# A change to a kernel

A Trainium2 kernel in raw Bass. Each change is traced through the code before it is run; then its result is given, and at the end why.

## The inputs

From the reference program:

~~~python
kernel_name = 'mk_xattn_ffn_d1_seqx_r4_57e658'
~~~

The reference program's inputs, by name, type and shape:

~~~text
x: float32 [4, 512, 256]
ctx_1024: float32 [4, 1601, 256]
L0_xattn_Wq: float32 [256, 256]
L0_xattn_bq: float32 [256]
L0_xattn_Wk: float32 [256, 256]
L0_xattn_bk: float32 [256]
L0_xattn_Wv: float32 [256, 256]
L0_xattn_bv: float32 [256]
L0_xattn_Wo: float32 [256, 256]
L0_xattn_bo: float32 [256]
L0_ffn_gate_w: float32 [8, 256]
L0_ffn_w_up: float32 [8, 768, 256]
L0_ffn_w_down: float32 [8, 256, 384]
L0_ffn_sg_gate: float32 [384, 256]
L0_ffn_sg_up: float32 [384, 256]
L0_ffn_sg_down: float32 [256, 384]
~~~

## The kernel

This version passes the check below. Parts that the changes do not touch are left out, as marked.

~~~python
from contextlib import ExitStack
import concourse.bass as bass
from concourse import mybir
P = 128
F32 = mybir.dt.float32
F32R = mybir.dt.float32r
BF16 = mybir.dt.bfloat16
I32 = mybir.dt.int32
ALU = mybir.AluOpType
ACT = mybir.ActivationFunctionType
AX = mybir.AxisListType
NUM_HEADS = 16
# ... lines 13 to 15 left out
DMA = 16
def build(nc, x, ctxT, wqT, bq, wkT, bk, wvT, bv, woT, bo, gwT, wupT, wdnT, sgT, suT, sdT, out):
    B, S, D = x.shape
    H = NUM_HEADS
    DK = D // H
# ... lines 21 to 23 left out
    C = D // P
    QT = S // P
    N = B * S
    T = N // P
    E = gwT.shape[1]
    HALF = sgT.shape[1]
    M = HALF // P
    TOP_K = 2
    NT = (TOP_K * N + E * (P - 1)) // P
# ... lines 33 to 40 stand in the diff
    Q_PART = (0, 0, 1, 1, 0, 2)
    K_PART = (0, 1, 0, 1, 2, 0)
    ROWS = DK * len(Q_PART)
    assert S == 512 and D == 256 and H == 2 * HH and ROWS == 96
    with ExitStack() as ctx:
        def sb(name, shape, dt=F32):
# ... lines 47 to 53 stand in the diff
        pv_bank = Bk[:, 3, :]
        xs_all = sb("x_res", [P, T, D])
        with nc.sbuf_tensor("w_down", [P, M, E * D], F32) as wdn:
            pass
        wdn_lo = sb("w_down_lo", [P, M, E * D], F32R)
        wsg = sb("w_sg", [P, C, HALF])
        wsu = sb("w_su", [P, C, HALF])
        wsd = sb("w_sd", [P, M, D])
        gw = sb("gate_w", [P, C, E])
        ident = sb("ident", [P, P])
        identb = sb("identb", [P, P], BF16)
        maskb = sb("maskb", [P, P], BF16)
# ... lines 66 to 71 stand in the diff
        st_a = sb("st_a", [P, T])
        st_c = sb("st_c", [P, T])
        mean = sb("mean", [P, T])
        rstd = sb("rstd", [P, T])
        std = sb("std", [P, T])
        credit = sb("credit", [P, 2])
        KB = 256
        REGION = 140 * KB
        with nc.sbuf_tensor("attention", [P, REGION], F32) as attention:
            pass
        MOE = 39 * KB
        with nc.sbuf_tensor("e_hT_hi", [P, 2, M, P], F32R) as e_hT_hi, \
                nc.sbuf_tensor("e_hT_lo", [P, 2, M, P], F32R) as e_hT_lo:
            pass
# ... lines 86 to 99 stand in the diff
            used[0] += words
            assert used[0] <= size[0], used[0] / KB
            return region[0][:, lo:lo + words]
        def parts_of(tensor, words):
            region[0], size[0], used[0] = tensor, words, 0
        xnT = part(C * N).rearrange("p (c n) -> p c n", c=C)
        cT = part(C * N).rearrange("p (c n) -> p c n", c=C)
        pT_at = [sum(HG * (S - P * j) for j in range(k)) for k in range(QT + 1)]
        pT_all = part(pT_at[QT])
        pT = [pT_all[:, pT_at[k]:pT_at[k + 1]].rearrange("p (h q) -> p h q", h=HG) for k in range(QT)]
        qstack = part(2 * HH * S // 2).bitcast(BF16).rearrange("p (a h n) -> p a h n", a=2, h=HH)
        kstack = part(2 * HH * S // 2).bitcast(BF16).rearrange("p (a h n) -> p a h n", a=2, h=HH)
        val = part(2 * S).rearrange("p (a n) -> p a n", a=2)
        rem = part(2 * S).rearrange("p (a n) -> p a n", a=2)
        parts = part(2 * 3 * S // 2).bitcast(BF16).rearrange("p (a i n) -> p a i n", a=2, i=3)
# ... lines 115 to 117 left out
        mrows = part(S // 2).bitcast(BF16)
        vaug = part(QT * H * 32).rearrange("p (k h w) -> p k h w", k=QT, h=H)
        oT = part(NG * S).rearrange("p (g n) -> p g n", g=NG)
        attn = part(QT * D).rearrange("p (k d) -> p k d", k=QT)
        attnT = part(C * S).rearrange("p (c n) -> p c n", c=C)
        cV = part(C * S).rearrange("p (c n) -> p c n", c=C)
        wq = part(C * D).rearrange("p (c n) -> p c n", c=C)
        wk = part(C * D).rearrange("p (c n) -> p c n", c=C)
        wv = part(C * D).rearrange("p (c n) -> p c n", c=C)
        wo = part(C * D).rearrange("p (c n) -> p c n", c=C)
        bv_bc = part(D)
        bo_bc = part(D)
# ... lines 130 to 136 stand in the diff
        xn2T = part(C * N).rearrange("p (c n) -> p c n", c=C)
        sg = part(M * S).rearrange("p (m n) -> p m n", m=M)
        lgT = [sg[0:E, b % M, :] for b in range(B)]
# ... lines 140 to 152 stand in the diff
        lg, io, io8, oh1, oh2, ra, rb, rslot = (te() for _ in range(8))
        selb = part(TE // 2).bitcast(BF16).rearrange("p (t e) -> p t e", e=E)
        m1, m2, i1, i2, dl, ex, sm = (part(T) for _ in range(7))
        k128 = part(E * T).rearrange("p (e k) -> p e k", e=E)
# ... lines 157 to 181 stand in the diff
            ("ld_k", "ld_q", "ld_ctx", "ld_v", "ld_o", "ld_cv", "ld_moe", "ld_up"))
        consts, pads, fills, pad_rows = sem("consts"), sem("pads"), sem("fills"), sem("pad_rows")
        xn_stored, acc_zeroed = sem("xn_stored"), sem("acc_zeroed")
        st_done, ln_step, std_ready, xs_ready = sem("st_done"), sem("ln_step"), sem("std_ready"), sem("xs_ready")
        mean_done = sem("mean_done")
        val_ready, part1_ready, rem_ready, part2_ready, parts_ready = (sem(n) for n in
            ("val_ready", "part1_ready", "rem_ready", "part2_ready", "parts_ready"))
        rows_in = [sem("rows_in0"), sem("rows_in1")]
        mpart_step, mparts_ready, max_in = (sem(n) for n in
            ("mpart_step", "mparts_ready", "max_in"))
        bo_added = sem("bo_added")
        pv_full, pv_free = sem("pv_full"), sem("pv_free")
        a_full, a_free, b_full, b_free = sem("a_full"), sem("a_free"), sem("b_full"), sem("b_free")
        p_masked, rc_ready, pool_turns = sem("p_masked"), sem("rc_ready"), sem("pool_turns")
        lt_full, lt_read, lg_read, logits_full, route, d_ready, ex_ready, sel_ready = (sem(n) for n in
            ("lt_full", "lt_read", "lg_read", "logits_full", "route", "d_ready", "ex_ready", "sel_ready"))
        rank_full, rank_read = sem("rank_full"), sem("rank_read")
        rconsts, experts_known = sem("rconsts"), sem("experts_known")
        hot_built, hot_full, lists_ready = sem("hot_built"), sem("hot_full"), sem("lists_ready")
# ... lines 201 to 210 stand in the diff
        stored = sem("stored")
        def heads_in_pair(k):
            return max(2, min(HG, 1024 // ((k + 1) * P)) & ~1)
        def heads_in_bank(k):
            return 1 if k < 2 else min(HG, 512 // (S - k * P))
# ... lines 216 to 223 left out
        SLOT = [("R", 0), ("PV", 0), ("R", 1), ("PV", 1), ("R", 2),
                ("S", 0), ("R", 3), ("S", 1), ("R", 4), ("S", 2), ("S", 3), ("R", 5), ("S", 4), ("S", 5),
                ("S", 6), ("S", 7), ("PV", 2), ("PV", 3), ("S", 8), ("MAX", 0), ("S", 9), ("S", 10)]
# ... lines 227 to 245 left out
        SPLITS = 8
        def piece(w, i):
            cut = C * E * 2 * HALF // SPLITS
            return w[:].rearrange("p c n -> p (c n)")[:, i * cut:(i + 1) * cut]
        block = ctx.enter_context(nc.Block())
        @block.sync
        def _(sp):
            x_t = x.rearrange("b (k p) d -> b p k d", p=P)
            def load_x(b):
                sp.dma_start(xs_all[:, b * QT:(b + 1) * QT, :], x_t[b]).then_inc(ld_x[b], DMA)
            def load_ctx(b, done):
                sp.dma_start(cT[:, :, b * S:(b + 1) * S],
                             ctxT[b].rearrange("(c p) n -> p c n", p=P)[:, :, 0:S]).then_inc(done, DMA)
            load_x(0)
            sp.dma_start(wk, wkT.rearrange("(c p) n -> p c n", p=P)).then_inc(ld_k, DMA)
            load_ctx(0, ld_k)
            sp.dma_start(wq, wqT.rearrange("(c p) n -> p c n", p=P)).then_inc(ld_q, DMA)
            sp.dma_start(bqc, bq).then_inc(ld_q, DMA)
            sp.dma_start(bkc, bk).then_inc(ld_q, DMA)
            load_x(1)
            sp.dma_start(wv, wvT.rearrange("(c p) n -> p c n", p=P)).then_inc(ld_v, DMA)
            sp.dma_start(bv_bc, bv.partition_broadcast(P)).then_inc(ld_v, DMA)
# ... lines 268 to 271 left out
            sp.dma_start(wo, woT.rearrange("(c p) n -> p c n", p=P)).then_inc(ld_o, DMA)
            sp.dma_start(bo_bc, bo.partition_broadcast(P)).then_inc(ld_o, DMA)
            def stack(half, u):
                for a, (dst, order) in enumerate(((qstack, Q_PART), (kstack, K_PART))):
                    sp.wait_ge(parts_ready, 2 * u + a + 1)
# ... lines 277 to 279 left out
            def max_rows(g, n):
                sp.wait_ge(b_free, n + 1)
                h = g % 2 * HG
                sp.dma_start(qstack[ROWS:ROWS + 3, g // 2, h:h + HG, :], mrows[0:3 * HG, :]).then_inc(max_in, DMA)
# ... lines 284 to 286 left out
            def batch(b, final):
                n_b = B_ATT + b * B_PER
                if not final:
                    sp.wait_ge(a_full, A_PRO + b * A_PER - 1)
# ... lines 291 to 293 left out
                if not final:
                    sp.wait_ge(b_full, n_b + B_SLOT)
                    stack(0, 2 * b + 2)
                max_rows(3, n_b + B_SLOT + MAX_AT)
                if final:
                    for w, w_dram in ((wsg, sgT), (wsu, suT), (wsd, sdT), (gw, gwT)):
                        sp.dma_start(w[:], w_dram.rearrange("(c p) n -> p c n", p=P)).then_inc(ld_moe, DMA)
                else:
                    max_rows(0, n_b + 2 * B_SLOT + MAX_AT)
                    sp.wait_ge(b_full, n_b + 3 * B_SLOT)
                    stack(1, 2 * b + 3)
                    max_rows(1, n_b + 3 * B_SLOT + MAX_AT)
                    sp.dma_start(wdn[:, bass.ds(b, 1), :], wdnT[bass.ds(b * P, P)].rearrange("p (o n) -> p o n", o=1)
                                 ).then_inc(ld_moe, DMA)
            sp.wait_ge(fills, 3)
# ... lines 309 to 327 stand in the diff
                for b in range(B):
                    sp.dma_start(y_sum[i][:, b * QT:(b + 1) * QT, :], rows_of(acc[i], b)).then_inc(y_in[i][b], DMA)
            sp.wait_ge(stored, DMA * 2 * B)
        @block.gpsimd
        def _(pool):
# ... lines 333 to 351 left out
            g.memset(zeros, 0.0).then_inc(fills, 1)
            g.memset(vaug, 1.0).then_inc(fills, 1)
            g.memset(credit[:, 0:1], 0.0).then_inc(s_yfree, 1)
# ... lines 355 to 357 left out
            g.tensor_tensor(xs_all[:], xs_all[:],
                            bo_bc.rearrange("p (o d) -> p o d", o=1).to_broadcast([P, T, D]),
                            ALU.add).then_inc(bo_added, 1)
            def pool_turn(signal, count):
                pool.wait_ge(signal, count)
                pool.sem_inc(pool_turns)
            def remainders(u):
                for a in range(2):
                    pool_turn(part1_ready, 2 * u + a + 1)
                    g.tensor_tensor(rem[:, a, :], val[:, a, :], parts[:, a, 0, :], ALU.subtract).then_inc(rem_ready, 1)
            def part3(u):
                for a in range(2):
                    pool_turn(part2_ready, 2 * u + a + 1)
                    g.tensor_tensor(parts[:, a, 2, :], rem[:, a, :], parts[:, a, 1, :],
                                    ALU.subtract).then_inc(parts_ready, 1)
# ... lines 373 to 390 left out
            g.iota(io, [[0, T], [1, E]], base=0, channel_multiplier=0,
                   allow_small_or_imprecise_dtypes=True).then_inc(rconsts, 1)
            g.iota(io8, [[0, T], [1, E]], base=E, channel_multiplier=0,
                   allow_small_or_imprecise_dtypes=True).then_inc(rconsts, 1)
            g.iota(k128, [[0, E], [P, T]], base=0, channel_multiplier=0,
                   allow_small_or_imprecise_dtypes=True).then_inc(rconsts, 1)
            g.iota(tio, [[1, NT], [0, E]], base=0, channel_multiplier=0,
# ... lines 398 to 403 left out
                g.iota(dst, pattern, base=base, channel_multiplier=per_partition,
                       allow_small_or_imprecise_dtypes=True).then_inc(rconsts, 1)
            count(io_slot, [[1, P]], 0, 0)
            count(io_tile, [[1, NT]], 0, 0)
# ... lines 408 to 427 stand in the diff
                                     bass.IndirectOffsetOnAxis(token_of[:, t:t + 1], 0)).then_inc(e_in[t % NX], DMA)
            def add_rows(t):
                i = SUM_OF[t]
                if SUMS[i][t]:
                    pool.wait_ge(added[i], DMA * SUMS[i][t])
                pool_turn(e_yr, t + 2)
                g.indirect_dma_start(acc[i], bass.IndirectOffsetOnAxis(token_of[:, t:t + 1], 0),
# ... lines 435 to 449 stand in the diff
        def _(pe):
            mm, tr = nc.tensor.matmul, nc.tensor.transpose
            def ln_transposes(b):
                pe.wait_ge(xs_ready, b + 1)
                for c in range(C):
                    for j in range(QT):
                        last = tr(Bk[:, 2 * LN_PAIR[b] + c, j * P:(j + 1) * P],
# ... lines 457 to 537 left out
            def slot(g, count, n_b, par_b, rows=None, projection=None, wait_rows=None,
                     pv=True):
                at = 0
                if projection:
                    projection(*rows)
                    at = 1
                if wait_rows:
                    pe.wait_ge(*wait_rows)
                for kind, j in SLOT:
                    if kind == "R" and rows:
                        rowmax_scores((g + 1) % NG, j, rows[0] + at + j, rows[1] + at + j)
                    elif kind == "PV" and pv:
                        probs_v((g - 1) % NG, count - 1, j)
                    elif kind == "S":
                        if j == 0:
                            pe.wait_ge(max_in, DMA * (count + 1))
                        skip = 1 if rows and j >= MAX_AT else 0
                        scoresT(g, j, n_b + j + skip, par_b + j + skip)
                    elif kind == "MAX" and rows:
                        maxima(n_b + MAX_AT, par_b + MAX_AT, count + 2)
# ... lines 558 to 568 left out
            def logits(b):
                if b == 0:
                    pe.wait_ge(ld_moe, DMA * (4 + M))
# ... lines 572 to 584 left out
            def batch(b, final):
# ... lines 586 to 594 left out
                for g in range(1, NG):
# ... lines 596 to 598 left out
                    rows = None if final and g == 3 else (n_a, par_a)
                    slot(g, count + g, n_b, par_b, rows, projection, wait_rows)
# ... lines 601 to 664 left out
            def shared_down(b):
                pe.wait_ge(s_yfree, b + 1)
                for m in range(M):
                    pe.wait_ge(s_h, b * M + m + 1)
# ... lines 669 to 672 left out
                last.then_inc(s_y, 1)
# ... lines 674 to 684 left out
            rank = Bk[:, 2, 0:TE].rearrange("p (t e) -> p t e", e=E)
            mm(rank, beforeb[:], selb, start=True, stop=False, skip_group_check=True)
            for s in range(1, T):
                mm(rank[:, s:T, :], onesb[:], selb[:, 0:T - s, :], start=False, stop=s == T - 1,
                   skip_group_check=True)
            for t in range(T):
                last = mm(Bk[:, 3, 0:E], onesb[:], selb[:, t, :], start=t == 0, stop=t == T - 1)
            last.then_inc(rank_full, 1)
            shared_up(0, 1)
            pe.wait_ge(rank_read, 2)
# ... lines 695 to 701 stand in the diff
            last.then_inc(hot_full, 1)
            shared_down(1)
            shared_up(2)
            def rows_t(t, a, x, filled, first=False):
                pe.wait_ge(e_in[x], DMA * filled)
                if not first:
                    pe.wait_ge(e_xTr, t)
                for c in range(C):
                    last = tr(Bk[:, 0, c * P:(c + 1) * P], e_x[:, x, c * P:(c + 1) * P], ident[:])
                last.then_inc(e_xt, 1)
            def expert(t):
                return pe.value_load(expert_of[0:1, bass.ds(t, 1)], min_val=0, max_val=E - 1)
# ... lines 714 to 723 left out
            def hidden_t(t, a, first=False):
# ... lines 725 to 727 left out
                for m in range(M):
                    last = tr(Bk[:, 1, m * P:(m + 1) * P], e_h[:, a, m * P:(m + 1) * P], ident[:])
                last.then_inc(e_ht, 1)
            def down(t, a, e):
                pe.wait_ge(e_hTr, t + 1)
                pe.wait_ge(e_yr, t + 1)
                cols = bass.ds(e * D, D)
                dst = Bk[:, 2, 0:D]
                for m in range(M):
                    mm(dst, e_hT_hi[:, a, m, :], wdn_hi[:, m, cols], start=m == 0, stop=False)
                    mm(dst, e_hT_hi[:, a, m, :], wdn_lo[:, m, cols], start=False, stop=False)
                    last = mm(dst, e_hT_lo[:, a, m, :], wdn_hi[:, m, cols], start=False, stop=m == M - 1)
                last.then_inc(e_yf, 1)
            pe.wait_ge(hot_read, 1)
            for t in range(2):
                rows_t(t, t, t, 1, t == 0)
            shared_down(2)
# ... lines 745 to 751 stand in the diff
            up(1, 1, first[1])
            rows_t(3, 1, 3, 1)
            pe.wait_ge(s_yfree, B)
            hidden_t(0, 0, True)
            up(2, 0, first[2])
            def slot(t, a, x, filled, more=True):
                e_down = expert(t - 3)
                if more:
                    rows_t(t + 1, 1 - a, x, filled)
                hidden_t(t - 2, a)
# ... lines 762 to 767 stand in the diff
                    slot(NX * i + 3 + j, (3 + j) % 2, j, i + 2)
            for t in range(3 + NX * LOOPS, NT):
                slot(t, t % 2, (t + 1) % NX, (t + 1) // NX + 1, t + 1 < NT)
            e_last = [expert(t) for t in range(NT - 3, NT)]
# ... lines 772 to 781 left out
        def _(act):
            copy = lambda o, i: nc.scalar.activation(o, i, ACT.Copy)
# ... lines 784 to 787 left out
            def part1(u, n, w):
                if w is not None:
                    act.wait_ge(*w)
                for a in range(2):
                    act.wait_ge(*((val_ready, u + 1), (a_free, n + 1))[a])
                    copy(parts[:, a, 0, :], val[:, a, :]).then_inc(part1_ready, 1)
            def part2(u):
                for a in range(2):
                    act.wait_ge(rem_ready, 2 * u + a + 1)
                    copy(parts[:, a, 1, :], rem[:, a, :]).then_inc(part2_ready, 1)
            def ln_copy(b):
                act.wait_ge(b_full, LN_JOB[b] + 1)
                copy(xnT[:, :, b * S:(b + 1) * S], pair(Bk, LN_PAIR[b])).then_inc(b_free, 1)
# ... lines 801 to 806 left out
            def max_rows(n, par):
                act.wait_ge(b_full, n + 1)
                copy(mrows[0:3 * HG, :], bank(par)[0:3 * HG, :]).then_inc(b_free, 1)
# ... lines 810 to 823 left out
            def ln2_copies(b):
                for c in range(C):
                    n = B_LN2[b] + c
                    act.wait_ge(b_full, n + 1)
                    copy(xn2T[:, c, b * S:(b + 1) * S], bank(n)).then_inc(b_free, 1)
            def p_v(g, count):
                act.wait_ge(pv_full, count + 1)
                copy(oT[:, g, :], pv_bank).then_inc(pv_free, 1)
            def batch(b, final):
# ... lines 833 to 850 left out
                for tiles in A_TILES:
                    act.wait_ge(b_full, n + 1)
                    w = len(tiles) * P
                    copy(attnT.rearrange("p c n -> p (c n)")[:, tiles[0] * P:tiles[0] * P + w],
# ... lines 855 to 860 left out
            with act.Fori(0, B - 1) as b:
                batch(b, False)
            batch(B - 1, True)
            def logits_copy(b):
                act.wait_ge(lt_full, b + 1)
                copy(lgT[b], LOGITS_IN[b][0:E, :]).then_inc(lt_read, 1)
            ln2_copies(2)
            logits_copy(0)
            logits_copy(1)
# ... lines 870 to 876 stand in the diff
            act.wait_ge(d_ready, 1)
            nc.scalar.activation(ex, dl, ACT.Exp).then_inc(ex_ready, 1)
            gate = [A[:, 0, :], A[:, 2, :]]
            def shared_silu(b, m):
                act.wait_ge(s_up, b * M + m + 1)
                nc.scalar.activation(sg[:, m, :], gate[(b * M + m) % 2], ACT.Silu).then_inc(s_sg, 1)
# ... lines 883 to 899 stand in the diff
                     ).then_inc(e_xhi, 1)
            def silu(t, a):
                act.wait_ge(e_up, t + 1)
                nc.scalar.activation(e_sg[:, a, :], A[:, 2 * a, 0:HALF], ACT.Silu).then_inc(e_sgr, 1)
            def hidden_t(t, a):
                act.wait_ge(e_ht, t + 1)
                copy(e_hT_hi[:, a], Bk[:, 1, 0:M * P].rearrange("p (c n) -> p c n", c=M)).then_inc(e_hThi, 1)
# ... lines 907 to 914 left out
            def slot(t, a):
                rows_t(t + 1, 1 - a)
                hidden_t(t - 2, a)
                silu(t, a)
            with act.Fori(0, (NT - 5) // 2) as i:
                for j in range(2):
                    slot(2 * i + 3 + j, (3 + j) % 2)
            slot(NT - 2, (NT - 2) % 2)
            hidden_t(NT - 3, (NT - 3) % 2)
            silu(NT - 1, (NT - 1) % 2)
            hidden_t(NT - 2, (NT - 2) % 2)
            hidden_t(NT - 1, (NT - 1) % 2)
            for m in range(M):
# ... lines 928 to 934 stand in the diff
        def _(dve):
            v = nc.vector
            def moments(i, lo, hi, seen):
# ... lines 938 to 940 left out
                v.tensor_tensor(mean_, me, mo, ALU.add).then_inc(ln_step, 1)
                v.tensor_tensor(c, qe, qo, ALU.add).then_inc(ln_step, 1)
                v.tensor_tensor(a, me, mo, ALU.subtract).then_inc(ln_step, 1)
                dve.wait_ge(ln_step, 5 * i + 3)
                v.scalar_tensor_tensor(out=a, in0=a, scalar=0.25, in1=a, op0=ALU.mult,
                                       op1=ALU.mult).then_inc(ln_step, 1)
                v.tensor_scalar(mean_, mean_, 0.5, None, ALU.mult).then_inc(mean_done, 1)
                v.tensor_scalar(c, c, 1.0 / D, EPS, ALU.mult, ALU.add).then_inc(mean_done, 1)
                dve.wait_ge(ln_step, 5 * i + 4)
                dve.wait_ge(mean_done, 3 * i + 2)
                v.tensor_tensor(a, a, c, ALU.add).then_inc(ln_step, 1)
                dve.wait_ge(std_ready, i + 1)
                v.reciprocal(rstd[:, lo:hi], std[:, lo:hi]).then_inc(mean_done, 1)
# ... lines 954 to 960 left out
            def statistics(b):
                dve.wait_ge(ld_x[b], DMA)
                for j in range(QT):
                    v.bn_stats(stats[:, b * QT + j, :], xs_all[:, b * QT + j, :]).then_inc(st_done, 1)
# ... lines 965 to 970 left out
            def remainders(u):
                for a in range(2):
                    dve.wait_ge(part1_ready, 2 * u + a + 1)
                    v.tensor_tensor(rem[:, a, :], val[:, a, :], parts[:, a, 0, :], ALU.subtract).then_inc(rem_ready, 1)
# ... lines 975 to 987 left out
            def add_v(n, par):
# ... lines 989 to 991 left out
                v.tensor_tensor(vaug[:, :, :, 0:DK], vv, bb, ALU.add).then_inc(a_free, 1)
# ... lines 993 to 999 left out
            def rowmax(j, n, par):
# ... lines 1001 to 1009 left out
                v.tensor_reduce(dst, src, AX.X, ALU.max, negate=True).then_inc(a_free, 1)
            def max_parts(n, g_count):
# ... lines 1012 to 1015 left out
                v.tensor_tensor(mrem, mneg, mparts[:, :, 0, :], ALU.subtract).then_inc(mpart_step, 1)
# ... lines 1017 to 1019 left out
                v.tensor_tensor(mparts[:, :, 2, :], mrem, mparts[:, :, 1, :], ALU.subtract).then_inc(mparts_ready, 1)
# ... lines 1021 to 1033 left out
            def batch(b, final):
# ... lines 1035 to 1050 left out
                for i in range(2):
# ... lines 1052 to 1054 left out
                    v.reciprocal(rci, o[:, :, :, DK]).then_inc(rc_ready, 1)
                    dve.wait_ge(rc_ready, 2 * b + i + 1)
                    v.tensor_tensor(attn[:, 2 * i:2 * i + 2, :].rearrange("p k (h i) -> p k h i", h=H),
                                    o[:, :, :, 0:DK],
                                    rci.rearrange("p k (h o) -> p k h o", o=1).to_broadcast([P, 2, H, DK]),
                                    ALU.mult).then_inc(a_free, 1)
# ... lines 1061 to 1067 left out
                rows = xs_all[:, bass.ds(b * QT, QT), :]
                v.tensor_tensor(rows, pair(A, par).rearrange("p a (k d) -> p (a k) d", k=2), rows,
                                ALU.add).then_inc(a_free, 1)
                dve.wait_ge(a_free, n + 1)
                for j in range(QT):
                    v.bn_stats(stats[:, bass.ds(b * QT + j, 1), :],
                               xs_all[:, bass.ds(b * QT + j, 1), :]).then_inc(st_done, 1)
# ... lines 1075 to 1083 left out
            def link(ins):
                steps[0] += 1
                ins.then_inc(route, 1)
                dve.wait_ge(route, steps[0])
# ... lines 1088 to 1093 left out
            def shared_h(b, m):
                dve.wait_ge(s_sg, b * M + m + 1)
                up_ = (A[:, 1, :], A[:, 3, :])[(b * M + m) % 2]
                v.tensor_tensor(sg[:, m, :], up_, sg[:, m, :], ALU.mult).then_inc(s_h, 1)
            def shared_y(b):
                dve.wait_ge(s_y, b + 1)
                rows = xs_all[:, bass.ds(b * QT, QT), :]
                v.tensor_tensor(rows, Bk[:, 2:4, :].rearrange("p a (k d) -> p (a k) d", k=2), rows,
                                ALU.add).then_inc(s_yfree, 1)
            link(v.tensor_reduce(m1, lg, AX.X, ALU.max))
            link(v.tensor_tensor(ra, lg, over_e(m1), ALU.is_equal))
            link(v.scalar_tensor_tensor(out=ra, in0=ra, scalar=-float(E), in1=io8, op0=ALU.mult, op1=ALU.add))
            link(v.tensor_reduce(i1, ra, AX.X, ALU.min))
            link(v.tensor_tensor(oh1, io, over_e(i1), ALU.is_equal))
            link(v.scalar_tensor_tensor(out=rb, in0=oh1, scalar=LOWEST, in1=lg, op0=ALU.mult, op1=ALU.add))
            link(v.tensor_reduce(m2, rb, AX.X, ALU.max))
            link(v.tensor_tensor(ra, rb, over_e(m2), ALU.is_equal))
            link(v.scalar_tensor_tensor(out=ra, in0=ra, scalar=-float(E), in1=io8, op0=ALU.mult, op1=ALU.add))
            link(v.tensor_reduce(i2, ra, AX.X, ALU.min))
# ... lines 1113 to 1118 stand in the diff
            dve.wait_ge(rank_read, 1)
            link(v.tensor_tensor(k128, tot.rearrange("p (e o) -> p e o", o=1).to_broadcast([P, E, T]), k128,
                                 ALU.is_gt))
            link(v.tensor_reduce(tiles_of, k128, AX.X, ALU.add))
            link(v.tensor_tensor(ee, tiles_of.rearrange("p (o e) -> p o e", o=1).to_broadcast([P, E, E]), upto,
                                 ALU.mult))
            link(v.tensor_reduce(ends, ee, AX.X, ALU.add))
            link(v.tensor_tensor(base, ends, tiles_of, ALU.subtract))
            v.scalar_tensor_tensor(
                out=rslot, in0=base.rearrange("p (o e) -> p o e", o=1).to_broadcast([P, T, E]), scalar=float(P),
                in1=Bk[:, 2, 0:TE].rearrange("p (t e) -> p t e", e=E), op0=ALU.mult, op1=ALU.add
                ).then_inc(rank_read, 1)
            dve.wait_ge(rank_read, 2)
# ... lines 1132 to 1139 stand in the diff
            shared_h(0, 1)
            link(v.tensor_scalar(slot_hi, slotf, 1.0 / P, -0.5 + 0.5 / P, ALU.mult, ALU.add))
            link(v.scalar_tensor_tensor(out=slot_lo, in0=slot_hi, scalar=-float(P), in1=slotf,
                                        op0=ALU.mult, op1=ALU.add))
# ... lines 1144 to 1190 stand in the diff
            def hidden_lo(t, a):
                dve.wait_ge(e_hThi, t + 1)
                v.tensor_tensor(e_hT_lo[:, a], Bk[:, 1, 0:M * P].rearrange("p (c n) -> p c n", c=M),
                                e_hT_hi[:, a], ALU.subtract).then_inc(e_hTr, 1)
            def result(t, a, free=None):
                if free is not None:
                    dve.wait_ge(*free)
                dve.wait_ge(e_yf, t + 1)
                v.tensor_scalar(e_y[:, a, :], Bk[:, 2, 0:D], weight_of[:, bass.ds(t, 1)], None,
                                ALU.mult).then_inc(e_yr, 1)
            def freed(t):
                i = SUM_OF[t - 2]
# ... lines 1203 to 1227 stand in the diff
            hidden_lo(NT - 2, (NT - 2) % 2)
            result(NT - 3, (NT - 3) % 2, freed(NT - 3))
            hidden_lo(NT - 1, (NT - 1) % 2)
            result(NT - 2, (NT - 2) % 2, freed(NT - 2))
            result(NT - 1, (NT - 1) % 2, freed(NT - 1))
            def add_sum(i, at, ready):
                dve.wait_ge(*ready)
# ... lines 1235 to 1248 stand in the diff
    import numpy as np
    import concourse.bacc as bacc
    from concourse.bass_utils import run_bass_kernel_spmd
    def by_half(a):
# ... lines 1253 to 1276 left out
~~~

## The check

Each version is built for the chip and then run in the instruction-level simulator with its race detector on. The run must end, and the outputs must be finite and agree with the reference within bounds. A version can fail by a data race, a semaphore race, a deadlock, NaN or inf, wrong values, a read of memory that it has not written, or a refusal by the build. The simulator fills memory that was never written with NaN and refuses most reads of bytes that still belong to an earlier tile.

## Change 1, to the kernel above

~~~diff
--- before.py
+++ after.py
@@ -33,8 +33,9 @@
     NT += 1 - NT % 2
     assert M == B - 1
     NJ = TOP_K * T
-    NCOL = 5
+    NCOL = 2
     NX = 4
+    WHO = 2 * TOP_K
     SUM_OF = [t % 2 for t in range(NT - 3)] + [0, 0, 0]
     SUMS = [[SUM_OF[:t].count(i) for t in range(NT + 1)] for i in range(2)]
     SCALE = float(DK) ** -0.5
@@ -47,7 +48,7 @@
             return ctx.enter_context(nc.sbuf_tensor(name, shape, dt))
         def sem(name):
             return ctx.enter_context(nc.semaphore(name))
-        xn_d = nc.dram_tensor("normed_rows", (N + P, D), F32, kind="Internal").ap()
+        xn_d = nc.dram_tensor("normed_rows", (N + P, D + WHO), F32, kind="Internal").ap()
         acc = [nc.dram_tensor(f"sum_rows{i}", (N + P, D), F32, kind="Internal").ap() for i in range(2)]
         A = ctx.enter_context(nc.psum_tensor("set_a", [P, 4, 512], F32))
         Bk = ctx.enter_context(nc.psum_tensor("set_b", [P, 4, 512], F32))
@@ -66,6 +67,7 @@
         beforeb = sb("beforeb", [P, P], BF16)
         onesb = sb("onesb", [P, P], BF16)
         expert_of = sb("expert_of", [P, NT], I32)
+        expert_f = sb("expert_f", [P, NT])
         token_of = sb("token_of", [P, NT], I32)
         weight_of = sb("weight_of", [P, NT])
         stats = sb("stats", [P, T, 6])
@@ -86,14 +88,16 @@
         moe = sb("moe", [P, MOE])
         e_xT_hi = sb("e_xT_hi", [P, 2, C, P], F32R)
         e_xT_lo = sb("e_xT_lo", [P, 2, C, P], F32R)
-        wdn_hi = sb("w_down_hi", [P, M, E * D], F32R)
-        ROUTER = 34 * KB
-        with nc.sbuf_tensor("router", [P, ROUTER], F32) as router:
-            pass
+        e_x = sb("e_x", [P, NX, D + WHO])
+        e_w = sb("e_w", [P, 2, TOP_K])
         wup_hi = sb("wup_hi", [P, C, E * 2 * HALF], F32R)
         with nc.sbuf_tensor("wup", [P, C, E * 2 * HALF], F32) as wup:
             pass
         wup_lo = sb("wup_lo", [P, C, E * 2 * HALF], F32R)
+        ROUTER = 24 * KB
+        with nc.sbuf_tensor("router", [P, ROUTER], F32) as router:
+            pass
+        wdn_hi = sb("w_down_hi", [P, M, E * D], F32R)
         region, size, used = [attention], [REGION], [0]
         def part(words):
             lo = used[0]
@@ -130,7 +134,7 @@
         rc = part(QT * H).rearrange("p (k h) -> p k h", k=QT)
         bqc = part(2)
         bkc = part(2)
-        zeros = part(D)
+        zeros = part(D + WHO)
         xs = [attn, attnT.rearrange("p c (k d) -> p (c k) d", d=D)]
         parts_of(moe, MOE)
         xn2 = part(T * D).rearrange("p (t d) -> p t d", t=T)
@@ -140,13 +144,10 @@
         TE = T * E
         parts_of(moe, MOE)
         part(2 * 2 * M * P)
-        e_x = part(NX * D).rearrange("p (a d) -> p a d", a=NX)
         e_sg = part(2 * HALF).rearrange("p (a d) -> p a d", a=2)
         e_h = part(2 * HALF).rearrange("p (a d) -> p a d", a=2)
         e_y = xn2T[:, 0, 0:2 * D].rearrange("p (a d) -> p a d", a=2)
-        parts_of(router, ROUTER)
-        y_sum = [part(T * D).rearrange("p (t d) -> p t d", t=T) for _ in range(2)]
-        parts_of(router, ROUTER)
+        y_sum = [wup[:, i, 0:T * D].rearrange("p (t d) -> p t d", t=T) for i in range(2)]
         parts_of(router, ROUTER)
         def te():
             return part(TE).rearrange("p (t e) -> p t e", e=E)
@@ -157,25 +158,23 @@
         upto = part(E * E).rearrange("p (a b) -> p a b", a=E)
         tot, tiles_of, ends, base = (part(E) for _ in range(4))
         ee = part(E * E).rearrange("p (a b) -> p a b", a=E)
-        tio = part(NT * E).rearrange("p (t e) -> p t e", e=E)
-        tcmp = part(NT * E).rearrange("p (t e) -> p t e", e=E)
         tnum = part(NT)
-        expert_f = part(NT)
         tok = part(NT)
         slotf = part(NJ).rearrange("p (k t) -> p k t", k=TOP_K)
         slot_hi = part(NJ).bitcast(I32).rearrange("p (k t) -> p k t", k=TOP_K)
         slot_lo = part(NJ).rearrange("p (k t) -> p k t", k=TOP_K)
         own_lo = part(NJ).rearrange("p (k t) -> p k t", k=TOP_K)
-        wts = part(NJ).rearrange("p (k t) -> p k t", k=TOP_K)
-        wrem = part(NJ).rearrange("p (k t) -> p k t", k=TOP_K)
-        wpart = part(3 * NJ // 2).bitcast(BF16).rearrange("p (i k t) -> p i k t", i=3, k=TOP_K)
+        who = part(T * WHO).rearrange("p (t i) -> p t i", t=T)
         io_slot = part(P // 2).bitcast(BF16)
         io_tile = part(NT)
         row_of = part(NJ).rearrange("p (k t) -> p k t", k=TOP_K)
         io_p = part(1)
         io_np = part(1)
         in_tile = part(NJ * NT // 2).bitcast(BF16).rearrange("p (j t) -> p j t", j=NJ)
-        at_slot = part(NJ * P // 2).bitcast(BF16).rearrange("p (j i) -> p j i", j=NJ)
+        hot = part(NJ * P // 2)
+        at_slot = hot.bitcast(BF16).rearrange("p (j i) -> p j i", j=NJ)
+        tio = hot[:, 0:NT * E].rearrange("p (t e) -> p t e", e=E)
+        tcmp = hot[:, NT * E:2 * NT * E].rearrange("p (t e) -> p t e", e=E)
         at_tile = part(NJ * NCOL * NT // 2).bitcast(BF16).rearrange("p (j c t) -> p j c t", j=NJ, c=NCOL)
         ld_x = [sem(f"ld_x{b}") for b in range(B)]
         ld_k, ld_q, ld_ctx, ld_v, ld_o, ld_cv, ld_moe, ld_up = (sem(n) for n in
@@ -201,10 +200,11 @@
         s_up, s_sg, s_h, s_y, s_yfree = (sem(n) for n in ("s_up", "s_sg", "s_h", "s_y", "s_yfree"))
         e_in = [sem(f"e_in{i}") for i in range(NX)]
         added = [sem("added0"), sem("added1")]
-        dn_hi, dn_lo, e_hThi, hot_weights = sem("dn_hi"), sem("dn_lo"), sem("e_hThi"), sem("hot_weights")
-        hot_tiles, tiles_built, hot_read = sem("hot_tiles"), sem("tiles_built"), sem("hot_read")
+        dn_hi, dn_lo, e_hThi = sem("dn_hi"), sem("dn_lo"), sem("e_hThi")
+        hot_read = sem("hot_read")
         y_in = [[sem(f"y_in{i}_{c}") for c in range(B)] for i in range(2)]
         y_added = sem("y_added")
+        who_ready, who_stored, e_w2, e_wr = sem("who_ready"), sem("who_stored"), sem("e_w2"), sem("e_wr")
         up_hi, up_lo, wts_ready, e_xhi = (sem(n) for n in ("up_hi", "up_lo", "wts_ready", "e_xhi"))
         e_xt, e_xTr, e_up, e_sgr, e_hr, e_ht, e_hTr, e_yf, e_yr = (sem(n) for n in
             ("e_xt", "e_xTr", "e_up", "e_sgr", "e_hr", "e_ht", "e_hTr", "e_yf", "e_yr"))
@@ -309,19 +309,21 @@
             sp.dma_start(xn_d[N:N + P, :], zeros).then_inc(pad_rows, DMA)
             for rows in acc:
                 sp.dma_start(rows[0:N].rearrange("(t p) d -> p t d", p=P),
-                             zeros.rearrange("p (o d) -> p o d", o=1).to_broadcast([P, T, D])).then_inc(acc_zeroed, DMA)
+                             zeros[:, 0:D].rearrange("p (o d) -> p o d", o=1).to_broadcast([P, T, D])).then_inc(acc_zeroed, DMA)
             max_rows(1, B_GRP0 + MAX_AT)
             with sp.Fori(0, B - 1) as b:
                 batch(b, False)
             batch(B - 1, True)
             def rows_of(dram, b):
-                return dram[b * S:(b + 1) * S].rearrange("(k p) d -> p k d", p=P)
+                return dram[b * S:(b + 1) * S, 0:D].rearrange("(k p) d -> p k d", p=P)
             for b in range(B - 1):
                 sp.wait_ge(xs_ready, B + b + 1)
                 sp.dma_start(rows_of(xn_d, b), xn2[:, b * QT:(b + 1) * QT, :]).then_inc(xn_stored, DMA)
             sp.wait_ge(a_free, A_ALL)
             for c in range(C):
                 sp.dma_start(wup[:, c, :], wupT[c * P:(c + 1) * P]).then_inc(ld_up, DMA)
+            sp.wait_ge(who_ready, TOP_K)
+            sp.dma_start(xn_d[0:N, D:D + WHO].rearrange("(t p) i -> p t i", p=P), who).then_inc(who_stored, DMA)
             sp.wait_ge(e_up, NT)
             for i in (1, 0):
                 sp.wait_ge(added[i], DMA * SUMS[i][NT])
@@ -408,20 +410,10 @@
             count(row_of, [[0, TOP_K], [P, T]], -N, 0)
             count(io_p, [[0, 1]], 0, 1)
             count(io_np, [[0, 1]], N, 1)
-            def per_row(col):
-                return col.rearrange("p k (t o) -> p (k t) o", o=1).to_broadcast([P, NJ, NT])
-            pool.wait_ge(hot_tiles, 1)
-            g.tensor_tensor(at_tile[:, :, 0, :], in_tile, per_row(row_of), ALU.mult).then_inc(tiles_built, 1)
-            g.tensor_tensor(at_tile[:, :, 1, :], in_tile, per_row(own_lo), ALU.mult).then_inc(tiles_built, 1)
-            pool.wait_ge(hot_weights, 1)
-            for i in range(3):
-                g.tensor_tensor(at_tile[:, :, 2 + i, :], in_tile, per_row(wpart[:, i]), ALU.mult).then_inc(tiles_built, 1)
-            for m in range(M):
-                pool.wait_ge(dn_hi, m + 1)
-                g.tensor_tensor(wdn_lo[:, m, :], wdn[:, m, :], wdn_hi[:, m, :], ALU.subtract).then_inc(dn_lo, 1)
             pool.wait_ge(pad_rows, DMA)
             pool.wait_ge(acc_zeroed, 2 * DMA)
             pool.wait_ge(xn_stored, DMA * B)
+            pool.wait_ge(who_stored, DMA)
             pool.wait_ge(lists_ready, 1)
             def rows_in_tile(t):
                 g.indirect_dma_start(e_x[:, t % NX, :], None, xn_d,
@@ -435,15 +427,12 @@
                                      e_y[:, t % 2, :], None, compute_op=ALU.add).then_inc(added[i], DMA)
             for t in range(NX):
                 rows_in_tile(t)
-            for i in range(1, SPLITS, 2):
-                pool.wait_ge(up_hi, i + 1)
-                g.tensor_tensor(piece(wup_lo, i), piece(wup, i), piece(wup_hi, i), ALU.subtract).then_inc(up_lo, 1)
             for t in range(NX, NX + 2):
-                pool_turn(e_xt, t - NX + 1)
+                pool_turn(e_wr, t - NX + 1)
                 rows_in_tile(t)
             for t in range(NT):
                 if t + NX + 2 < NT:
-                    pool_turn(e_xt, t + 3)
+                    pool_turn(e_wr, t + 3)
                     rows_in_tile(t + NX + 2)
                 add_rows(t)
         @block.tensor
@@ -695,7 +684,6 @@
             shared_down(0)
             shared_up(1)
             pe.wait_ge(hot_built, 1)
-            pe.wait_ge(tiles_built, NCOL)
             for j in range(NJ):
                 last = mm(Bk[:, 0, 0:NCOL * NT], at_slot[:, j, :],
                           at_tile[:, j, :, :].rearrange("p c t -> p (c t)"), start=j == 0, stop=j == NJ - 1)
@@ -745,7 +733,6 @@
             pe.wait_ge(experts_known, 1)
             first = [expert(t) for t in range(3)]
             pe.wait_ge(up_lo, SPLITS)
-            pe.wait_ge(dn_lo, M)
             pe.wait_ge(s_h, (B - 1) * M)
             up(0, 0, first[0])
             rows_t(2, 0, 2, 1)
@@ -762,6 +749,7 @@
                 e_up = expert(t)
                 down(t - 3, 1 - a, e_down)
                 up(t, a, e_up)
+            pe.wait_ge(dn_lo, M)
             LOOPS = (NT - 4) // NX
             with pe.Fori(0, LOOPS) as i:
                 for j in range(NX):
@@ -870,7 +858,7 @@
             deviations(3, T - QT, T)
             logits_copy(2)
             act.wait_ge(xs_ready, 2 * B)
-            nc.scalar.dma_start(xn_d[(B - 1) * S:N].rearrange("(k p) d -> p k d", p=P),
+            nc.scalar.dma_start(xn_d[(B - 1) * S:N, 0:D].rearrange("(k p) d -> p k d", p=P),
                                 xn2[:, (B - 1) * QT:T, :]).then_inc(xn_stored, DMA)
             ln2_copies(3)
             logits_copy(3)
@@ -883,17 +871,21 @@
             def hi_parts(pieces):
                 for i in pieces:
                     copy(piece(wup_hi, i), piece(wup, i)).then_inc(up_hi, 1)
-            for b in range(2):
-                for m in range(M):
-                    shared_silu(b, m)
-                    if b == 0:
-                        copy(wdn_hi[:, m, :], wdn[:, m, :]).then_inc(dn_hi, 1)
+            shared_silu(0, 0)
+            shared_silu(0, 1)
             act.wait_ge(ld_up, DMA * C)
+            hi_parts(range(0, 1))
+            shared_silu(0, 2)
+            hi_parts(range(1, 3))
+            for m in range(M):
+                shared_silu(1, m)
+                hi_parts(range(m + 3, m + 4))
+            hi_parts(range(6, SPLITS))
             act.wait_ge(lists_ready, 1)
-            hi_parts(range(0, 2))
+            act.wait_ge(who_stored, DMA)
             for m in range(M):
                 shared_silu(2, m)
-                hi_parts(range(2 * m + 2, 2 * m + 4))
+                copy(wdn_hi[:, m, :], wdn[:, m, :]).then_inc(dn_hi, 1)
             def rows_t(t, a):
                 act.wait_ge(e_xt, t + 1)
                 copy(e_xT_hi[:, a], Bk[:, 0, 0:C * P].rearrange("p (c n) -> p c n", c=C)
@@ -928,7 +920,10 @@
                 shared_silu(3, m)
             o_t = out.rearrange("b (k p) d -> p (b k) d", p=P)
             for c in range(2 * B):
-                act.wait_ge(y_added, B + c + 1)
+                if c // 2 < B - 1:
+                    act.wait_ge(y_added, B + c + 1)
+                else:
+                    act.wait_ge(s_yfree, B + c % 2 + 1)
                 two = slice(2 * c, 2 * c + 2)
                 nc.scalar.dma_start(o_t[:, two, :], xs_all[:, two, :]).then_inc(stored, DMA)
         @block.vector
@@ -1113,6 +1108,14 @@
             link(v.tensor_tensor(oh2, io, over_e(i2), ALU.is_equal))
             v.tensor_tensor(dl, m2, m1, ALU.subtract).then_inc(d_ready, 1)
             v.tensor_tensor(selb, oh1, oh2, ALU.add).then_inc(sel_ready, 1)
+            for k, i_k in enumerate((i1, i2)):
+                v.tensor_copy(who[:, :, TOP_K + k:TOP_K + k + 1], i_k.rearrange("p (t o) -> p t o", o=1))
+            dve.wait_ge(ex_ready, 1)
+            link(v.tensor_scalar(sm, ex, 1.0, None, ALU.add))
+            v.reciprocal(who[:, :, 0:1], sm.rearrange("p (t o) -> p t o", o=1)).then_inc(who_ready, 1)
+            dve.wait_ge(who_ready, 1)
+            v.tensor_tensor(who[:, :, 1:2], ex.rearrange("p (t o) -> p t o", o=1), who[:, :, 0:1],
+                            ALU.mult).then_inc(who_ready, 1)
             shared_h(0, 0)
             dve.wait_ge(rank_full, 1)
             v.tensor_copy(tot, Bk[:, 3, 0:E]).then_inc(rank_read, 1)
@@ -1132,8 +1135,8 @@
             link(v.tensor_tensor(tcmp, ends.rearrange("p (o e) -> p o e", o=1).to_broadcast([P, NT, E]), tio,
                                  ALU.is_le))
             link(v.tensor_reduce(tnum, tcmp, AX.X, ALU.add))
-            link(v.tensor_scalar(expert_f, tnum, float(E - 1), None, ALU.min))
-            v.tensor_copy(expert_of[:], expert_f).then_inc(experts_known, 1)
+            link(v.tensor_scalar(expert_f[:], tnum, float(E - 1), None, ALU.min))
+            v.tensor_copy(expert_of[:], expert_f[:]).then_inc(experts_known, 1)
             for k, oh in enumerate((oh1, oh2)):
                 link(v.tensor_tensor(oh, oh, rslot, ALU.mult))
                 link(v.tensor_reduce(slotf[:, k, :], oh, AX.X, ALU.add))
@@ -1144,47 +1147,53 @@
             v.tensor_scalar(own_lo, slot_lo, -1.0, io_p, ALU.mult, ALU.add)
             def per_row(col):
                 return col.rearrange("p k (t o) -> p (k t) o", o=1).to_broadcast([P, NJ, NT])
-            v.tensor_tensor(in_tile, per_row(slot_hi),
-                            io_tile.rearrange("p (o t) -> p o t", o=1).to_broadcast([P, NJ, NT]),
-                            ALU.is_equal).then_inc(hot_tiles, 1)
+            link(v.tensor_tensor(in_tile, per_row(slot_hi),
+                                 io_tile.rearrange("p (o t) -> p o t", o=1).to_broadcast([P, NJ, NT]),
+                                 ALU.is_equal))
             shared_h(0, 2)
-            dve.wait_ge(ex_ready, 1)
-            link(v.tensor_scalar(sm, ex, 1.0, None, ALU.add))
-            link(v.reciprocal(wts[:, 0, :], sm))
-            link(v.tensor_tensor(wts[:, 1, :], ex, wts[:, 0, :], ALU.mult))
-            link(v.tensor_copy(wpart[:, 0], wts))
-            link(v.tensor_tensor(wrem, wts, wpart[:, 0], ALU.subtract))
-            link(v.tensor_copy(wpart[:, 1], wrem))
-            v.tensor_tensor(wpart[:, 2], wrem, wpart[:, 1], ALU.subtract).then_inc(hot_weights, 1)
+            v.tensor_tensor(at_tile[:, :, 0, :], in_tile, per_row(row_of), ALU.mult)
+            v.tensor_tensor(at_tile[:, :, 1, :], in_tile, per_row(own_lo), ALU.mult)
             def hot_slots(js):
                 for j in js:
                     k, t = divmod(j, T)
                     last = v.tensor_scalar(at_slot[:, j, :], io_slot, slot_lo[:, k, t:t + 1], None, ALU.is_equal)
                 return last
+            def lo_part(i):
+                dve.wait_ge(up_hi, i + 1)
+                v.tensor_tensor(piece(wup_lo, i), piece(wup, i), piece(wup_hi, i), ALU.subtract).then_inc(up_lo, 1)
             hot_slots(range(0, T))
             shared_y(0)
             hot_slots(range(T, T + T // 2))
             shared_h(1, 0)
             hot_slots(range(T + T // 2, NJ)).then_inc(hot_built, 1)
             shared_h(1, 1)
+            lo_part(0)
             shared_h(1, 2)
+            lo_part(1)
             dve.wait_ge(hot_full, 1)
             lists = Bk[:, 0, 0:NCOL * NT].rearrange("p (c t) -> p t c", c=NCOL)
-            link(v.tensor_reduce(tok, lists[:, :, 0:2], AX.X, ALU.add))
-            v.tensor_reduce(weight_of[:], lists[:, :, 2:NCOL], AX.X, ALU.add).then_inc(hot_read, 1)
+            v.tensor_reduce(tok, lists, AX.X, ALU.add).then_inc(hot_read, 1)
+            dve.wait_ge(hot_read, 1)
             v.tensor_scalar(token_of[:], tok, io_np, None, ALU.add).then_inc(lists_ready, 1)
             shared_y(1)
-            def lo_part(i):
-                dve.wait_ge(up_hi, i + 1)
-                v.tensor_tensor(piece(wup_lo, i), piece(wup, i), piece(wup_hi, i), ALU.subtract).then_inc(up_lo, 1)
+            lo_part(2)
+            lo_part(3)
             for m in range(M):
                 shared_h(2, m)
-                lo_part(2 * m)
-            lo_part(SPLITS - 2)
+                lo_part(m + 4)
+            lo_part(SPLITS - 1)
             def rows_lo(t, a):
                 dve.wait_ge(e_xhi, t + 1)
                 v.tensor_tensor(e_xT_lo[:, a], Bk[:, 0, 0:C * P].rearrange("p (c n) -> p c n", c=C),
                                 e_xT_hi[:, a], ALU.subtract).then_inc(e_xTr, 1)
+            def weights(t, x, first=False):
+                if not first:
+                    dve.wait_ge(e_wr, t - 1)
+                both = e_w[:, x % 2, :]
+                v.scalar_tensor_tensor(out=both, in0=e_x[:, x, D + TOP_K:D + WHO], scalar=expert_f[:, bass.ds(t, 1)],
+                                       in1=e_x[:, x, D:D + TOP_K], op0=ALU.is_equal, op1=ALU.mult).then_inc(e_w2, 1)
+                dve.wait_ge(e_w2, t + 1)
+                v.tensor_reduce(weight_of[:, bass.ds(t, 1)], both, AX.X, ALU.add).then_inc(e_wr, 1)
             def hidden(t, a):
                 dve.wait_ge(e_sgr, t + 1)
                 v.tensor_tensor(e_h[:, a, :], A[:, 2 * a + 1, 0:HALF], e_sg[:, a, :], ALU.mult).then_inc(e_hr, 1)
@@ -1203,25 +1212,34 @@
                 return added[i], DMA * SUMS[i][t - 1]
             rows_lo(0, 0)
             rows_lo(1, 1)
+            weights(0, 0, True)
+            weights(1, 1, True)
             shared_y(2)
             hidden(0, 0)
             rows_lo(2, 0)
+            weights(2, 2)
             hidden(1, 1)
             rows_lo(3, 1)
+            weights(3, 3)
+            for m in range(M):
+                dve.wait_ge(dn_hi, m + 1)
+                v.tensor_tensor(wdn_lo[:, m, :], wdn[:, m, :], wdn_hi[:, m, :], ALU.subtract).then_inc(dn_lo, 1)
             hidden_lo(0, 0)
             hidden(2, 0)
-            def slot(t, a, free):
+            def slot(t, a, x, free):
                 rows_lo(t + 1, 1 - a)
+                weights(t + 1, x)
                 hidden_lo(t - 2, a)
                 result(t - 3, 1 - a, free)
                 hidden(t, a)
             for t in range(3, 5):
-                slot(t, t % 2, None)
-            with dve.Fori(0, (NT - 7) // 2) as i:
-                for j in range(2):
-                    slot(2 * i + 5 + j, (5 + j) % 2, (added[j], DMA * (i + 1)))
-            t = NT - 2
-            slot(t, t % 2, freed(t - 3))
+                slot(t, t % 2, (t + 1) % NX, None)
+            LOOPS = (NT - 7) // NX
+            with dve.Fori(0, LOOPS) as i:
+                for j in range(NX):
+                    slot(NX * i + 5 + j, (5 + j) % 2, (6 + j) % NX, (added[j % 2], DMA * (2 * i + j // 2 + 1)))
+            for t in range(5 + NX * LOOPS, NT - 1):
+                slot(t, t % 2, (t + 1) % NX, freed(t - 3))
             hidden_lo(NT - 3, (NT - 3) % 2)
             result(NT - 4, (NT - 4) % 2, freed(NT - 4))
             hidden(NT - 1, (NT - 1) % 2)
@@ -1235,14 +1253,17 @@
                 v.tensor_tensor(xs_all[:, at, :], xs_all[:, at, :], y_sum[i][:, at, :], ALU.add).then_inc(y_added, 1)
             for m in range(M):
                 shared_h(3, m)
-            for b in range(B - 1):
+            for b in range(B):
                 add_sum(1, slice(b * QT, (b + 1) * QT), (y_in[1][b], DMA))
-            shared_y(3)
-            dve.wait_ge(s_yfree, B + 1)
-            add_sum(1, slice(T - QT, T), (y_in[1][B - 1], DMA))
             for c in range(2 * B):
                 dve.wait_ge(y_added, c // 2 + 1)
                 add_sum(0, slice(2 * c, 2 * c + 2), (y_in[0][c // 2], DMA))
+            dve.wait_ge(s_y, B)
+            for i in range(2):
+                dve.wait_ge(y_added, B + 2 * (B - 1) + i + 1)
+                rows = xs_all[:, (B - 1) * QT + 2 * i:(B - 1) * QT + 2 * i + 2, :]
+                v.tensor_tensor(rows, Bk[:, 2 + i, :].rearrange("p (k d) -> p k d", k=2), rows,
+                                ALU.add).then_inc(s_yfree, 1)
 def kernel(x, ctx_1024, L0_xattn_Wq, L0_xattn_bq, L0_xattn_Wk, L0_xattn_bk, L0_xattn_Wv, L0_xattn_bv,
            L0_xattn_Wo, L0_xattn_bo, L0_ffn_gate_w, L0_ffn_w_up, L0_ffn_w_down, L0_ffn_sg_gate,
            L0_ffn_sg_up, L0_ffn_sg_down):
~~~

### Trace

1. Hunks in order.
- NCOL goes 5 to 2, and WHO=4 is new.
- `xn_d` rows become D+4=260 wide. `expert_f`, `e_x` and `e_w` become SBUF tensors.
- `wdn_hi` and `router` move behind `wup_lo`, with ROUTER 24 KiB. `zeros` grows by 4 words.
- `e_x` leaves `moe`. `y_sum` lies on `wup`. `tio`/`tcmp` lie on `at_slot`.
- `who` and semaphores `who_ready`, `who_stored`, `e_w2`, `e_wr` arrive. `hot_tiles`, `hot_weights`, `tiles_built` go.
- SP stores `who`. Pool loses at_tile, wdn_lo and wup_lo work, and its refills wait on `e_wr`.
- PE loses `tiles_built`, and its `dn_lo` wait moves later. ACT reorders hi copies.
- DVE gains `who`, at_tile, all lo parts, `weights`, a four-way loop and a new tail.

2. Sizes. `y_sum` takes 0:T*D=4096 words of an `E*2*HALF` row. Names and sizes point to E=8, HALF=384, B=4, T=16, so the row is 6144 words. `NT` is 5112//128=39, already odd. Router words: eight te 1024, selb 64, small vectors 112, k128 128, upto/tot group/ee 160, tnum and tok 78, slots 128, who 64, io_slot 64, io_tile 39, row_of 32, io 2, in_tile 624, hot 2048, at_tile 1248. The sum is 5815, below 6144, so the assert holds. `tio`+`tcmp` take 624 of hot's 2048.

3. Total space in bytes. Resident tensors before `attention` come to about 53112 (x_res 16384, w_down_lo 24576, wsg/wsu/wsd 9216, the rest small). From the attention base: 39936 + 4096 + 4160 + 16 + 98304 + 24576 = 171088. Total is about 224200 before padding. The earlier version came to about 219868 by the same count. The Trainium skill gives 229376 active bytes and about 208 KiB after a descriptor scratch, but the passing version already exceeds 208 KiB, so that reserve cannot apply here in full. The 4.3 KiB growth stays inside 229376 by about 5 KiB. This leaves a small doubt over the exact limit. `zeros` grows 16 bytes in a 140 KiB region whose slack depends on left-out lines.

4. Overlays. Offsets from the attention base, before padding: e_x 44032, wup_hi 48208 to 97360, wup 97360 to 146512, router/wdn_hi from 146512. Attention ends at 143360, so router no longer touches it. Is wup_hi safe over pT, qstack and kstack? ACT copies only after `act.wait_ge(ld_up, DMA * C)`, and SP loads after `sp.wait_ge(a_free, A_ALL)`, the last output-projection add, which follows PE's score and probability matmuls. The zero-row DMA sources near the top of attention lay under `wup` in both layouts; lines inside SP's batch that could order them are left out, and the change adds no new pair there. `e_x` is first written after `lists_ready`, later still.

5. wdn_hi over router. Readers of router are the `who` DMA, PE's at_slot/at_tile matmuls and DVE's `tok`/`io_np`. ACT waits `lists_ready` 1 and `who_stored` 16 first, and `lists_ready` follows `hot_full`. `weights` later needs `expert_f`, now outside router. Nothing else of router is read afterwards.

6. `who`. Columns 2 and 3 are copied with no increment. DVE's later `who_ready` increments follow them in its strict FIFO, and `link(... sm ...)` waits between. Column 1 reads column 0 after `dve.wait_ge(who_ready, 1)`. SP waits for 2. `dve.wait_ge(ex_ready, 1)` needs ACT's Exp, which needs `d_ready`, incremented just above. The DMA writes columns D:D+4, while the row stores write 0:D, so bytes are disjoint; pool waits for all three stores. Pad rows get 260 zeros.

7. at_tile on DVE. `in_tile` is now linked, so its reader sees it, and `own_lo` precedes it. `row_of` comes from pool's iota; DVE's rconsts wait stands in left-out lines. `row_of` is counted just before `io_p`, which DVE already uses for `own_lo`. PE's `hot_built` comes from a later DVE instruction than both multiplies, so dropping `tiles_built` loses nothing. Multiples of 128 down to -2048 are exact in bf16. `lists` reduces two columns, and `hot_read` 1 is waited before token_of.

8. Deadlock in the shared phase? ACT: silu(0,0), (0,1), hi0, silu(0,2), hi1-2, silu(1,m) with hi3-5, hi6-7, then `lists_ready`. DVE: h(1,0), hot_built, h(1,1), lo0, h(1,2), lo1, hot_full. PE issues `shared_up(1)` before waiting `hot_built`, and its third part needs h(1,0), which stands before `hot_built`. lo0 and lo1 need hi0-1, which wait only on ld_up and early silus. All eight hi copies precede ACT's lists wait. No cycle.

9. Expert start. DVE: rows_lo(0), rows_lo(1), weights(0), weights(1), y(2), hidden(0), ... weights(3), then three wdn_lo. PE's `dn_lo` wait comes after rows_t(3) and hidden_t(0), and before the first `down`. ACT made `dn_hi` before rows_t(0). The order closes.

10. `weights`. For tile 0: e_x[:,0] was gathered, PE waited e_in, then e_xt, e_xhi and rows_lo(0), so the data has landed. in0 and in1 are SBUF from partition 0, and the scalar is `[P,1]` fp32. `e_w2` reaches t+1 before the reduce. Reusing e_w slot t%2 waits `e_wr` t-1, the reduce of t-2. Refill of tile 4 waits e_wr 1; at t=0 tile 6 waits e_wr 3, the last reader of tile 2; the last refill, tile 38, waits 35, after tile 34.

11. Is weight_of ready for result? slot(3) runs weights(4), which waited e_wr 3, before result(0). At the end, result(38) has no e_wr wait. Yet hidden(37) is queued after weights(38) and feeds e_hr, then e_yf, which results 37 and 38 wait on through the in-order DVE. That chain orders it.

12. DVE loop. LOOPS=(39-7)//4=8. Trip 0, j=0: slot(5), x=2 for tile 6, added[0] 16. Middle i=4, j=3: slot(24), tile 25, x=1; result(21) needs add 19, of odd sum count 10, and 2*4+1+1=10. Last i=7, j=3: slot(36), result(33), add 31, count 16=2*7+1+1. Then slot(37), with x=38%4=2. The counts agree.

13. Tail. y_sum loads wait `e_up` NT, so wup_lo readers are finished. add_sum(1) brings y_added to 4, add_sum(0) to 12. The final adds wait 11 and 12, which are chunks 6 and 7. s_yfree stands at 4 (credit plus y(0..2)) and becomes 5 and 6; ACT waits 5 for c=6 and 6 for c=7. Columns match: bank 2+i holds two 256-wide rows. Bank reading waits `s_y` B.

14. Weighing. No fault was followed to a failure. The riskiest new access is the early overwrite of attention and router bytes by wup_hi and wdn_hi, closed by `act.wait_ge(ld_up, DMA * C)` and `act.wait_ge(who_stored, DMA)`. The remaining doubt is the space limit and unseen lines. The forecast is that the version passes.

Verdict before the run: it passes the check (chance of passing: 79 in 100).

### Result

The version passed the check. It also gave the right result on a Trainium2 chip.

## Why change 1 passed

A near version failed with a data race:

~~~text
RaceCondition: Single-core race (core 0)
WRITE(w_down_hi) without proper synchronization with prior op READ(router) that updates who_stored to 16, but this WRITE only waited on who_stored >= 0. The prior op is SDMA packets on HWDGE queue of SP (qSPDynamicHW) engines 0,1,2,3,4,5,6,7,8,9,10,11,12,13,14,15 (#146 on engine 0).
Prior Instruction I-224 :  SP DMACopy wait:S[who_ready]>=2 out=[dt.float32@normed_rows_set+256:[[260, 128], [33280, 16], [1, 4]]] in=[dt.float32@router_set+1694:[[6144, 128], [4, 16], [1, 4]]] queue=qSPDynamicHW mode=Copy oob_is_err=True cce_op=AluOpType.bypass single_packet=False ant_dge_precooked=True  update:S[who_stored]+=16
[cut]
~~~

From that version to this one:

~~~diff
--- before.py
+++ after.py
@@ -90,5 +90,5 @@
         e_xT_lo = sb("e_xT_lo", [P, 2, C, P], F32R)
         e_x = sb("e_x", [P, NX, D + WHO])
-        e_w = sb("e_w", [P, TOP_K])
+        e_w = sb("e_w", [P, 2, TOP_K])
         wup_hi = sb("wup_hi", [P, C, E * 2 * HALF], F32R)
         with nc.sbuf_tensor("wup", [P, C, E * 2 * HALF], F32) as wup:
@@ -883,4 +883,5 @@
             hi_parts(range(6, SPLITS))
             act.wait_ge(lists_ready, 1)
+            act.wait_ge(who_stored, DMA)
             for m in range(M):
                 shared_silu(2, m)
@@ -1186,9 +1187,12 @@
                 v.tensor_tensor(e_xT_lo[:, a], Bk[:, 0, 0:C * P].rearrange("p (c n) -> p c n", c=C),
                                 e_xT_hi[:, a], ALU.subtract).then_inc(e_xTr, 1)
-            def weights(t, x):
-                v.scalar_tensor_tensor(out=e_w[:], in0=e_x[:, x, D + TOP_K:D + WHO], scalar=expert_f[:, bass.ds(t, 1)],
+            def weights(t, x, first=False):
+                if not first:
+                    dve.wait_ge(e_wr, t - 1)
+                both = e_w[:, x % 2, :]
+                v.scalar_tensor_tensor(out=both, in0=e_x[:, x, D + TOP_K:D + WHO], scalar=expert_f[:, bass.ds(t, 1)],
                                        in1=e_x[:, x, D:D + TOP_K], op0=ALU.is_equal, op1=ALU.mult).then_inc(e_w2, 1)
                 dve.wait_ge(e_w2, t + 1)
-                v.tensor_reduce(weight_of[:, bass.ds(t, 1)], e_w[:], AX.X, ALU.add).then_inc(e_wr, 1)
+                v.tensor_reduce(weight_of[:, bass.ds(t, 1)], both, AX.X, ALU.add).then_inc(e_wr, 1)
             def hidden(t, a):
                 dve.wait_ge(e_sgr, t + 1)
@@ -1209,6 +1213,6 @@
             rows_lo(0, 0)
             rows_lo(1, 1)
-            weights(0, 0)
-            weights(1, 1)
+            weights(0, 0, True)
+            weights(1, 1, True)
             shared_y(2)
             hidden(0, 0)
~~~

The change declares `wdn_hi` after `router`, whose `with ... pass` block has already given its space back. `w_down_hi` therefore lies on the router bytes, and `who` is among them. Likely the easiest break is ACT's `copy(wdn_hi[:, m, :], wdn[:, m, :])` overwriting `who` while SP's store to `xn_d` still reads it.

`act.wait_ge(lists_ready, 1)` does not cover that store. It follows DVE's and PE's list work, and nothing in that chain waits for the DMA. `act.wait_ge(who_stored, DMA)` does: the Trainium skill states that only the full 16 means a DMA's data has landed.

The near version lacks that line in hunk 2. Its message names exactly this pair: WRITE(w_down_hi) against READ(router) by I-224, with the write having waited only on `who_stored >= 0`. The source it prints, `router_set+1694` with `[4, 16], [1, 4]`, is `who`: the `part` calls before it sum to 1694 words, and its shape is T=16 by WHO=4.

The deciding rule, that an engine's write over a DMA's source must be synchronized with that DMA's completion (here by a wait on `who_stored`), comes from the message; the skill gives the count. In the passing kernel before the change, no `who` store existed and `wdn_hi` lay before `router`, not on it.

The trace in hindsight. Step 5 decided it: it names the `who` DMA as a reader of router and closes it with `who_stored` 16; step 14 ranks that access as riskiest.

False, step 5: "Readers of router are the `who` DMA, PE's at_slot/at_tile matmuls and DVE's `tok`/`io_np`". PE also reads `selb`, ACT reads `dl`, and DVE's routing operations read `lg`, `rslot` and others; all of these come earlier, so the closure stands.

False, step 3: "4.3 KiB growth". 224200 - 219868 = 4332 bytes, 4.23 KiB.

Steps 3, 4, 7 and 8 leaned on left-out lines (slack in attention, SP's batch, the rconsts wait, `shared_up`). The pass settles the space limit, and in the simulator those orderings.

To carry over. When a move puts a tensor on space that another tensor gave back, list every reader of the old bytes, including any DMA added by the same change, and find what orders each ahead of the first overwrite, for the `who` DMA here a wait for its full count.
